# A change to a kernel

A Trainium2 kernel in Tile for eight cores. Each change is traced through the code before it is run; then its result is given, and at the end why.

## The inputs

From the reference program:

~~~python
kernel_name = 'mk_decoder_postln_d1_seqx_r8_d9b96c'
~~~

The reference program's inputs, by name, type and shape, before any split over the cores:

~~~text
x: bfloat16 [1, 1024, 128]
ctx_1024: bfloat16 [1, 6404, 128]
L0_attn_U: bfloat16 [128, 32]
L0_xattn_Wq: bfloat16 [128, 128]
L0_xattn_bq: bfloat16 [128]
L0_xattn_Wk: bfloat16 [128, 128]
L0_xattn_bk: bfloat16 [128]
L0_xattn_Wv: bfloat16 [128, 128]
L0_xattn_bv: bfloat16 [128]
L0_xattn_Wo: bfloat16 [128, 128]
L0_xattn_bo: bfloat16 [128]
L0_ffn_clip_x: bfloat16 [1]
L0_ffn_clip_down: bfloat16 [1]
L0_ffn_w_gate: bfloat16 [352, 128]
L0_ffn_w_up: bfloat16 [352, 128]
L0_ffn_w_down: bfloat16 [128, 352]
~~~

## The kernel

This version passes the check below.

~~~python
import math
import concourse.tile as tile
import concourse.bass as bass
from concourse import mybir
from concourse.masks import make_identity
F32 = mybir.dt.float32
BF = mybir.dt.bfloat16
HF = mybir.dt.float16
I32 = mybir.dt.int32
I8 = mybir.dt.int8
ACT = mybir.ActivationFunctionType
ALU = mybir.AluOpType
AX = mybir.AxisListType
T = 1024
D = 128
S = 6404
H = 16
NT = 50
NL = S - NT * 128
FI = 352
EPS = 1e-5
MAGIC = 12582912.0
QMAX = 127.0
LOGIT_SAFE = 60.0
def input_shard_spec():
    return {}
def kernel(tc, ins, outs):
    nc = tc.nc
    x, ctx, U = ins["x"], ins["ctx_1024"], ins["L0_attn_U"]
    out = outs[0]
    groups = [list(range(8))]
    PE, VE, SC, PO, SP = nc.tensor, nc.vector, nc.scalar, nc.gpsimd, nc.sync
    ET = mybir.EngineType
    with tc.sbuf_pool(name="const", bufs=1) as cp, tc.sbuf_pool(name="work", bufs=1) as wp, \
            tc.sbuf_pool(name="roll", bufs=4) as rp, tc.psum_pool(name="psacc", bufs=1) as pa, \
            tc.manual_schedule(engines={ET.PE, ET.Activation, ET.DVE, ET.SP}):
        def st(shape, dt, name, pool=wp, **kw):
            return pool.tile(shape, dt, name=name, **kw)
        xall = st([128, 8, D], BF, "xall")
        x_v = x[0, :, :].rearrange("(p n) d -> p n d", p=128)
        SP.dma_start(out=xall[:, 0:4, :], in_=x_v[:, 0:4, :])
        u_sb = st([D, 32], BF, "u_sb")
        SC.dma_start(out=u_sb[:], in_=U[:, :])
        SP.dma_start(out=xall[:, 4:8, :], in_=x_v[:, 4:8, :])
        wts = {}
        for nm in ("Wk", "Wq", "Wv", "Wo"):
            wts[nm] = st([D, D], BF, nm)
        cols = st([D, 3], BF, "cols")
        ctx_sb = st([128, NT, D], BF, "ctx_sb")
        ctx_v = ctx[0, 0:NT * 128, :].rearrange("(p n) d -> p n d", p=128)
        chunks = [(c * 4, min(4, NT - c * 4)) for c in range((NT + 3) // 4)]
        bo_row = st([1, D], BF, "bo_row")
        clips = st([1, 2], BF, "clips")
        ctx_l = st([32, D], BF, "ctx_l")
        wg_sb = st([128, 3, D], BF, "wg_sb")
        wu_sb = st([128, 3, D], BF, "wu_sb")
        wd_sb = st([D, FI], BF, "wd_sb")
        def load_w(nm):
            SP.dma_start(out=wts[nm][:], in_=ins["L0_xattn_" + nm][:, :])
        def load_col(i, nm):
            SP.dma_start(out=cols[:, i:i + 1], in_=ins["L0_xattn_" + nm][:].unsqueeze(1))
        def load_ctx(a, b):
            SP.dma_start(out=ctx_sb[:, a:b, :], in_=ctx_v[:, a:b, :])
        load_ctx(0, 4)
        load_w("Wk")
        load_w("Wq")
        load_col(0, "bq")
        load_col(1, "bk")
        load_w("Wv")
        load_ctx(4, 12)
        load_ctx(12, 31)
        load_ctx(31, 50)
        load_w("Wo")
        load_col(2, "bv")
        SP.dma_start(out=ctx_l[0:NL, :], in_=ctx[0, NT * 128:S, :])
        SP.dma_start(out=ctx_l[NL:32, :], in_=ctx[0, S - 32:S - NL, :])
        SP.dma_start(out=bo_row[:], in_=ins["L0_xattn_bo"][:].unsqueeze(0))
        SP.dma_start(out=clips[:, 0:1], in_=ins["L0_ffn_clip_x"][:].unsqueeze(0))
        SP.dma_start(out=clips[:, 1:2], in_=ins["L0_ffn_clip_down"][:].unsqueeze(0))
        for w_sb, nm in ((wg_sb, "w_gate"), (wu_sb, "w_up")):
            w = ins["L0_ffn_" + nm]
            SP.dma_start(out=w_sb[:, 0:2, :], in_=w[0:256, :].rearrange("(c p) d -> p c d", p=128))
            SP.dma_start(out=w_sb[0:96, 2, :], in_=w[256:352, :])
        SP.dma_start(out=wd_sb[:], in_=ins["L0_ffn_w_down"][:, :])
        zrow = st([1, 512], BF, "zrow", cp)
        VE.memset(zrow[:], 0.0)
        SC.preload_act_table_set("natural_log_exp_and_others")
        pid_pe = PE.partition_id()
        eps = st([128, 1], F32, "eps", cp)
        VE.memset(eps[:], EPS)
        identb = st([128, 128], BF, "identb", cp)
        make_identity(nc, identb[:])
        ja = st([96, T], BF, "ja")
        VE.memset(ja[:], -1.0)
        xaug = st([128, 8, D + 1], BF, "xaug")
        PO.memset(xaug[:, :, D:D + 1], 1.0)
        pidx = st([128, 4], I32, "pidx", cp)
        PO.iota(pidx[:], pattern=[[0, 4]], base=0, channel_multiplier=1)
        hidx = st([128, 4], I32, "hidx", cp)
        PO.iota(hidx[:], pattern=[[8, 4]], base=0, channel_multiplier=0)
        VE.tensor_scalar(pidx[:], pidx[:], 24, None, op0=ALU.bitwise_and)
        hmask = st([128, 4], F32, "hmask", cp)
        VE.tensor_tensor(hmask[:], pidx[:], hidx[:], op=ALU.is_equal)
        VE.tensor_scalar(hmask[:], hmask[:], 1.0 / math.sqrt(8.0), None, op0=ALU.mult)
        bidx = st([128, H], I32, "bidx", cp)
        PO.iota(bidx[:], pattern=[[-8, H]], base=0, channel_multiplier=1)
        ident = st([128, 128], F32, "ident", cp)
        ones_row = st([1, 128], F32, "ones_row", cp)
        VE.memset(ones_row[:], 1.0)
        for w_sb in (wg_sb, wu_sb):
            PO.memset(w_sb[96:128, 2, :], 1.0)
        pid_ve = VE.partition_id()
        kT = st([128, NT * 128], HF, "kT")
        vt = st([128, NT, H, 32], HF, "vt")
        u3 = st([D, 3, 32], BF, "u3")
        SC.copy(u3[:], u_sb[:].unsqueeze(1).to_broadcast([D, 3, 32]))
        PO.tensor_copy(xaug[:, :, 0:D], xall[:])
        cmat = st([128, 128], BF, "cmat", cp)
        PO.tensor_scalar(cmat[:], identb[:], -1.0 / D, None, op0=ALU.add)
        bcol = st([128, 2], F32, "bcol", cp)
        PO.tensor_copy(bcol[:, 0:2], cols[:, 0:2])
        bqm = st([128, 4], F32, "bqm", cp)
        PO.tensor_scalar(bqm[:], hmask[:], bcol[:, 0:1], None, op0=ALU.mult)
        vt_odd = vt[:].rearrange("p n (a b h) s -> p n a b h s", a=2, b=2)[:, :, :, 1, :, :]
        def vt_const(a, b):
            PO.memset(vt[:, a:b, :, 24:25], 1.0)
            for i in range(2):
                PO.memset(vt_odd[:, a:b, i, :, 0:16], 0.0)
        vt_const(0, 4)
        PO.tensor_copy(ident[:], identb[:])
        for a, b in ((4, 12), (12, 24), (24, 36), (36, NT)):
            vt_const(a, b)
        def weights(v, g):
            return v[..., 16:25] if g % 2 == 0 else v[..., 0:25]
        def acc_rows(h, g):
            return acc[32 * h:32 * h + (9 if g % 2 == 0 else 25), g // 2, :]
        quads = [slice(32 * j, 32 * j + 32) for j in range(4)]
        def prep_chunk(c, tile3):
            t0, n = chunks[c]
            tp = tile3(0, [128, 4, 128], BF, "tp")
            for i in range(n):
                for q in quads:
                    PE.transpose(tp[q, i, :], ctx_sb[:, t0 + i, q], identb[:])
            cT = st([128, 4, 128], BF, "cT", rp)
            VE.tensor_copy(cT[:, 0:n, :], tp[:, 0:n, :])
            key_max(c - 1, kT[:, t0 * 128 - 512:t0 * 128])
            yield 1
            kp = tile3(1, [128, 4, 128], F32, "kp")
            for q in quads:
                PE.matmul(kp[q, 0:n, :], wts["Wk"][:, q], cT[:, 0:n, :], start=True, stop=True)
            VE.tensor_scalar(kT[:, t0 * 128:(t0 + n) * 128], kp[:, 0:n, :], bcol[:, 1:2], None, op0=ALU.add)
            yield 1
            vp = tile3(2, [128, 4, 128], F32, "vp")
            for i in range(n):
                for q in quads:
                    PE.matmul(vp[q, i, :], cT[:, i, q], wts["Wv"][:], start=True, stop=True)
            VE.tensor_copy(vt[:, t0:t0 + n, :, 16:24], vp[:, 0:n, :].rearrange("p n (h d) -> p n h d", d=8))
            yield 1
        kmx = st([128, len(chunks) + 1], F32, "kmx")
        def key_max(c, keys):
            VE.tensor_reduce(kmx[:, c:c + 1], keys, axis=AX.XY if len(keys.shape) == 3 else AX.X, op=ALU.max,
                             apply_absolute_value=True)
        kl = st([128, 4, 32], HF, "kl")
        vl = st([128, H, 32], HF, "vl")
        def norm_stats(src, name, eps=eps):
            stats = st([128, 6], F32, name + "_st")
            VE.bn_stats(stats[:], src)
            mv = st([128, 2], F32, name + "_mv")
            VE.bn_aggr(mv[:], stats[:])
            rstd = st([128, 2], F32, name + "_rs")
            SC.activation(rstd[:, 0:1], mv[:, 1:2], ACT.Ln, bias=eps[:])
            SC.activation(rstd[:, 1:2], rstd[:, 0:1], ACT.Exp, scale=-0.5)
            return mv, rstd
        def layernorm(dst, src, name, eps=eps):
            mv, rstd = norm_stats(src, name, eps)
            cent = st([128, D], F32, name + "_c")
            VE.tensor_scalar(cent[:], src, mv[:, 0:1], None, op0=ALU.subtract)
            VE.tensor_scalar(dst, cent[:], rstd[:, 1:2], None, op0=ALU.mult)
            return cent, rstd
        acc = pa.tile([128, 3, 128], F32, name="acc")
        PE.matmul(acc[:], zrow[:, 0:128], zrow[:, 0:384], start=True, stop=False, skip_group_check=True)
        o2 = acc[:, 2, :]
        x1 = st([128, D], F32, "x1")
        qb = st([128, 4, 128], HF, "qb")
        with tc.psum_pool(name="ps0", bufs=1) as p0:
            def bank(i, shape, dt, name):
                return p0.tile(shape, dt, name=name, tag="b%d" % i)
            xT = st([128, 8, 128], BF, "xT")
            yc = st([128, 8, 32], BF, "yc")
            ysq = st([128, 8, 32], F32, "ysq")
            nn = st([128, 8], F32, "nn")
            p1 = st([128, 8, 128], BF, "p1")
            tps = [bank(i, [128, 4, 128], BF, "xtp%d" % i) for i in range(2)]
            for n in range(4):
                PE.transpose(tps[0][:, n, :], xall[:, n, :], identb[:])
            VE.tensor_copy(xT[:, 0:4, :], tps[0][:])
            otp = bank(2, [128, 128], BF, "otp")
            PE.transpose(otp[:], xall[:, bass.ds(pid_pe, 1), :].rearrange("p a d -> p (a d)"), identb[:])
            for n in range(4):
                PE.transpose(tps[1][:, n, :], xall[:, 4 + n, :], identb[:])
            xoT = st([128, 128], BF, "xoT")
            SC.copy(xoT[:], otp[:])
            SC.copy(xT[:, 4:8, :], tps[1][:])
            yip = bank(5, [96, 128], F32, "yip")
            ycps = [bank(3 + j, [128, 4, 32], F32, "ycp%d" % j) for j in range(2)]
            yps = [bank(6 - 4 * j, [32, 512], F32, "yp%d" % j) for j in range(2)]
            def y_cols(j):
                for n in range(4):
                    PE.matmul(ycps[j][:, n, :], xT[:, 4 * j + n, :], u_sb[:], start=True, stop=True)
                SC.copy(yc[:, 4 * j:4 * j + 4, :], ycps[j][:])
            def y_norm(j):
                VE.tensor_tensor(ysq[:, 4 * j:4 * j + 4, :], yc[:, 4 * j:4 * j + 4, :], yc[:, 4 * j:4 * j + 4, :], op=ALU.mult)
                VE.tensor_reduce(nn[:, 4 * j:4 * j + 4], ysq[:, 4 * j:4 * j + 4, :], axis=AX.X, op=ALU.add, negate=True)
            yi = st([96, 128], BF, "yi")
            ib = st([96, 128], BF, "ib")
            isq = st([96, 128], F32, "isq")
            PE.matmul(yip[:], u3[:], xoT[:], start=True, stop=True)
            VE.tensor_copy(yi[:], yip[:])
            VE.tensor_tensor(isq[:], yi[:], yi[:], op=ALU.mult)
            VE.tensor_copy(ib[:], isq[:])
            VE.tensor_scalar(ib[0:32, :], yi[0:32, :], 2.0, None, op0=ALU.mult)
            VE.tensor_tensor(ib[64:96, :], isq[64:96, :], ib[64:96, :], op=ALU.subtract)
            y_cols(0)
            PE.matmul(yps[0][:], u_sb[:], xT[:, 0:4, :], start=True, stop=True)
            SC.copy(ja[0:32, 0:512], yps[0][:])
            y_norm(0)
            y_cols(1)
            PE.matmul(yps[1][:], u_sb[:], xT[:, 4:8, :], start=True, stop=True)
            SC.copy(ja[0:32, 512:1024], yps[1][:])
            y_norm(1)
            dps = [bank(j, [128, 4, 128], F32, "dp%d" % j) for j in range(2)]
            ap = bank(2, [128, D + 1], F32, "ap")
            wqp = bank(3, [128, 128], F32, "wqp")
            PE.matmul(wqp[:], cmat[:], wts["Wq"][:], start=True, stop=True)
            ctp = bank(5, [128, 4, 128], BF, "ctp")
            apT = bank(3, [128, 128], F32, "apT")
            for n in range(8):
                if n == 4:
                    for i in range(4):
                        PE.transpose(ctp[:, i, :], ctx_sb[:, i, :], identb[:])
                PE.matmul(dps[n // 4][:, n % 4, :], ja[:, n * 128:n * 128 + 128], ib[:], start=True, stop=True)
            wq32 = st([128, 128], F32, "wq32")
            VE.tensor_copy(wq32[:], wqp[:])
            wq16 = st([128, 128], HF, "wq16")
            VE.tensor_copy(wq16[:], wq32[:])
            xqp = bank(4, [128, 128], F32, "xqp")
            PE.matmul(xqp[:], xoT[:], wq16[:], start=True, stop=True)
            cT0 = st([128, 4, 128], BF, "cT", rp)
            VE.tensor_copy(cT0[:], ctp[:])
            xq_own = st([128, 128], F32, "xq_own")
            VE.tensor_copy(xq_own[:], xqp[:])
            for n in range(8):
                SC.activation(p1[:, n, :], dps[n // 4][:, n % 4, :], ACT.Exp, bias=nn[:, n:n + 1])
                PE.matmul(ap[:], p1[:, n, :], xaug[:, n, :], start=(n == 0), stop=(n == 7))
                PE.matmul(apT[:], xaug[:, n, 0:D], p1[:, n, :], start=(n == 0), stop=(n == 7))
            ckp = bank(6, [128, 512], F32, "ckp")
            PE.matmul(ckp[:], wts["Wk"][:], cT0[:], start=True, stop=True)
            apTs = st([128, 128], F32, "apTs")
            SC.copy(apTs[:], apT[:])
            qrp = bank(1, [128, 128], F32, "qrp")
            PE.matmul(qrp[:], apTs[:], wq32[:], start=True, stop=True)
            cvp = bank(4, [128, 4, 128], F32, "cvp")
            for i in range(4):
                PE.matmul(cvp[:, i, :], cT0[:, i, :], wts["Wv"][:], start=True, stop=True)
            den = ap[:, D:D + 1]
            h1 = st([128, D], F32, "h1")
            VE.scalar_tensor_tensor(h1[:], xall[:, bass.ds(pid_ve, 1), :].rearrange("p a d -> p (a d)"), den, ap[:, 0:D],
                                    op0=ALU.mult, op1=ALU.add)
            r1 = st([128, 2], F32, "r1")
            VE.reciprocal(r1[:, 0:1], den)
            st1 = st([128, 6], F32, "st1")
            VE.bn_stats(st1[:], h1[:])
            VE.tensor_tensor(r1[:, 1:2], r1[:, 0:1], r1[:, 0:1], op=ALU.mult)
            mv1 = st([128, 2], F32, "mv1")
            VE.bn_aggr(mv1[:], st1[:])
            rs1 = st([128, 3], F32, "rs1")
            SC.activation(rs1[:, 0:1], mv1[:, 1:2], ACT.Ln, bias=eps[:], scale=r1[:, 1:2])
            SC.activation(rs1[:, 1:2], rs1[:, 0:1], ACT.Exp, scale=-0.5)
            SC.activation(kT[:, 0:512], ckp[:], ACT.Identity, bias=bcol[:, 1:2])
            qrow = st([128, 128], HF, "qrow")
            VE.scalar_tensor_tensor(qrow[:], qrp[:], r1[:, 0:1], xq_own[:], op0=ALU.mult, op1=ALU.add)
            dg = st([128, 128], HF, "dg")
            VE.tensor_scalar(dg[:], identb[:], rs1[:, 1:2], None, op0=ALU.mult)
            qps = [bank(3 + 2 * i, [128, 128], F32, "qp%d" % i) for i in range(2)]
            for i in range(2):
                PE.matmul(qps[i][:], qrow[:], dg[:], start=True, stop=True)
            VE.scalar_tensor_tensor(qb[:, 0:2, :], qps[0][:].unsqueeze(1).to_broadcast([128, 2, 128]), bcol[:, 0:1],
                                    hmask[:, 0:2].unsqueeze(2).to_broadcast([128, 2, 128]), op0=ALU.add, op1=ALU.mult)
            for h in (2, 3):
                SC.activation(qb[:, h, :], qps[1][:], ACT.Identity, scale=hmask[:, h:h + 1], bias=bqm[:, h:h + 1])
            VE.tensor_copy(vt[:, 0:4, :, 16:24], cvp[:].rearrange("p n (h d) -> p n h d", d=8))
            VE.tensor_tensor(rs1[:, 2:3], rs1[:, 1:2], r1[:, 0:1], op=ALU.mult)
            VE.tensor_scalar(x1[:], h1[:], mv1[:, 0:1], rs1[:, 2:3], op0=ALU.subtract, op1=ALU.mult)
        pp = None
        def ps_p(shape, dt, name):
            return pp.tile(shape, dt, name=name, tag="prep", bufs=1)
        def prep_any(i, shape, dt, name):
            return ps_p(shape, dt, name)
        def prep_left():
            VE.memset(kl[:], 0.0)
            VE.memset(vl[:], 0.0)
            tp = ps_p([128, 32], BF, "tpl")
            PE.transpose(tp[:], ctx_l[:], identb[0:32, 0:32])
            cT = st([128, 32], BF, "cTl")
            VE.tensor_copy(cT[:], tp[:])
            yield 1
            kp = ps_p([128, 32], F32, "kpl")
            PE.matmul(kp[:], wts["Wk"][:], cT[:], start=True, stop=True)
            for g in range(4):
                r = slice(32 * g, 32 * g + 32)
                VE.tensor_scalar(kl[r, g, :], kp[r, :], bcol[r, 1:2], None, op0=ALU.add)
            yield 1
            vp = ps_p([128, 128], F32, "vpl")
            for g in range(4):
                PE.matmul(vp[32 * g:32 * g + 32, :], cT[:], wts["Wv"][:], start=True, stop=True)
            for g in range(4):
                r = slice(32 * g, 32 * g + NL)
                VE.tensor_copy(vl[r, 4 * g:4 * g + 4, 16:24],
                               vp[r, 32 * g:32 * g + 32].rearrange("p (h d) -> p h d", d=8))
                VE.memset(vl[r, 4 * g:4 * g + 4, 24:25], 1.0)
            key_max(len(chunks), kl[:])
            yield 1
        wqT = {}
        wsc = {}
        def prep_ffn_in(nm, w_sb):
            amax = st([128, 3], F32, "amax_" + nm)
            VE.tensor_reduce(amax[:], w_sb[:], axis=AX.X, op=ALU.max, apply_absolute_value=True)
            sc = st([128, 3], F32, "sc_" + nm)
            VE.tensor_scalar(sc[:], amax[:], 1.0 / QMAX, None, op0=ALU.mult)
            inv = st([128, 3], F32, "inv_" + nm)
            VE.reciprocal(inv[:], sc[:])
            wsc[nm] = sc
            yield 1
            qi = st([128, 3, D], F32, "qi_" + nm)
            qib = st([128, 3, D], BF, "qib_" + nm)
            for c in range(3):
                VE.tensor_scalar(qi[:, c, :], w_sb[:, c, :], inv[:, c:c + 1], MAGIC, op0=ALU.mult, op1=ALU.add)
            VE.tensor_scalar(qib[:], qi[:], MAGIC, None, op0=ALU.subtract)
            VE.memset(qib[96:128, 2, :], 0.0)
            yield 1
            yield 1
            wp_ = ps_p([128, 3, 128], BF, "wp_" + nm)
            for c in range(3):
                for q in quads:
                    PE.transpose(wp_[q, c, :], qib[:, c, q], identb[:])
            wqT[nm] = st([128, 3, 128], BF, "wqT_" + nm)
            VE.tensor_copy(wqT[nm][:], wp_[:])
            yield 1
        wdT = st([128, 2, 3, 128], BF, "wdT")
        def prep_ffn_out():
            amd = st([128, 1], F32, "amd")
            VE.tensor_reduce(amd[:], wd_sb[:], axis=AX.X, op=ALU.max, apply_absolute_value=True)
            scd = st([128, 1], F32, "scd")
            VE.tensor_scalar(scd[:], amd[:], 1.0 / QMAX, None, op0=ALU.mult)
            invd = st([128, 1], F32, "invd")
            VE.reciprocal(invd[:], scd[:])
            qd = st([128, FI], F32, "qd")
            wds = st([128, 384], F32, "wds")
            wdh = st([128, 2, 384], BF, "wdh")
            VE.tensor_scalar(qd[:], wd_sb[:], invd[:], MAGIC, op0=ALU.mult, op1=ALU.add)
            yield 1
            VE.memset(wds[:, FI:], 0.0)
            VE.tensor_scalar(wds[:, 0:FI], qd[:], MAGIC, scd[:], op0=ALU.subtract, op1=ALU.mult)
            VE.tensor_copy(wdh[:, 0, :], wds[:])
            yield 1
            VE.tensor_tensor(wdh[:, 1, :], wds[:], wdh[:, 0, :], op=ALU.subtract)
            yield 1
            for i in range(2):
                wdp = ps_p([128, 3, 128], BF, "wdp%d" % i)
                for c in range(3):
                    for j, q in enumerate(quads):
                        PE.transpose(wdp[q, c, :], wdh[:, i, c * 128 + 32 * j:c * 128 + 32 * j + 32], identb[:])
                VE.tensor_copy(wdT[:, i, :, :], wdp[:])
                yield 1
        sgl = st([1, 2, 128], F32, "sgl")
        x1b = st([128, D], F32, "x1b")
        def prep_rows():
            sg = st([1, 2], F32, "sg")
            SC.activation(sg[:], clips[:], ACT.Exp, scale=-1.0)
            yield 1
            VE.tensor_scalar(sg[:], sg[:], 1.0, QMAX, op0=ALU.add, op1=ALU.mult)
            VE.reciprocal(sg[:], sg[:])
            for i in range(2):
                VE.tensor_scalar(sgl[:, i, :], ones_row[:], sg[:, i:i + 1], None, op0=ALU.mult)
            bvw = st([128, 128], BF, "bvw")
            VE.tensor_copy(bvw[:], cols[:, 2:3].to_broadcast([128, 128]))
            ones_rowb = st([1, 128], BF, "ones_rowb")
            VE.memset(ones_rowb[:], 1.0)
            yield 1
            yield 1
            bp = ps_p([128, 128], F32, "bvo")
            PE.matmul(bp[:], bvw[:], wts["Wo"][:], start=True, stop=False)
            PE.matmul(bp[:], ones_rowb[:], bo_row[:], start=False, stop=True)
            VE.tensor_tensor(x1b[:], bp[:], x1[:], op=ALU.add)
            yield 1
            wc = st([128, D], F32, "wc")
            both = ((x1b, x1b[:]), (wc, wts["Wo"][:]))
            m = st([128, 2], F32, "m")
            for i, (_, src) in enumerate(both):
                VE.tensor_reduce(m[:, i:i + 1], src, axis=AX.X, op=ALU.add)
            VE.tensor_scalar(m[:], m[:], 1.0 / D, None, op0=ALU.mult)
            for i, (dst, src) in enumerate(both):
                VE.tensor_scalar(dst[:], src, m[:, i:i + 1], None, op0=ALU.subtract)
            yield 1
            VE.tensor_copy(wo2[:, 0, :], wc[:])
            VE.tensor_tensor(wo2[:, 1, :], wc[:], wo2[:, 0, :], op=ALU.subtract)
            yield 1
            add_x1b()
            yield 1
        def add_x1b():
            PE.matmul(o2, ident[:], x1b[:], start=False, stop=False, skip_group_check=True)
        wo2 = st([128, 2, D], BF, "wo2")
        def steps():
            for c in range(1, len(chunks)):
                yield from prep_chunk(c, prep_any)
            yield from prep_bound()
        flag = st([1, 1], I32, "flag")
        def prep_bound():
            blk = st([128, H], F32, "blk")
            VE.tensor_scalar(bidx[:], bidx[:], -8, None, op0=ALU.bitwise_and)
            VE.tensor_scalar(blk[:], bidx[:], 0, None, op0=ALU.is_equal)
            qabs = st([128, 128], F32, "qabs")
            VE.tensor_reduce(qabs[:], qb[:].rearrange("p h q -> p q h"), axis=AX.X, op=ALU.max, apply_absolute_value=True)
            kmax = st([128, 1], F32, "kmax")
            key_max(len(chunks) - 1, kT[:, 512 * (len(chunks) - 1):])
            VE.tensor_reduce(kmax[:], kmx[:], axis=AX.X, op=ALU.max)
            VE.tensor_scalar(blk[:], blk[:], kmax[:], None, op0=ALU.mult)
            yield 1
            bnp = ps_p([H, 128], F32, "bnp")
            PE.matmul(bnp[:], blk[:], qabs[:], start=True, stop=True)
            bnd = st([H, 1], F32, "bnd")
            VE.tensor_reduce(bnd[:], bnp[:], axis=AX.X, op=ALU.max)
            yield 1
            bnt = ps_p([1, H], F32, "bnt")
            PE.transpose(bnt[:], bnd[:], ident[0:H, 0:H])
            bn1 = st([1, 1], F32, "bn1")
            VE.tensor_reduce(bn1[:], bnt[:], axis=AX.X, op=ALU.max)
            VE.tensor_scalar(flag[:], bn1[:], LOGIT_SAFE, None, op0=ALU.is_gt)
            yield 1
        def steps2():
            yield from prep_left()
            yield from prep_ffn_in("g", wg_sb)
            yield from prep_ffn_in("u", wu_sb)
            yield from prep_ffn_out()
            yield from prep_rows()
        accs = st([128, 2, 128], F32, "accs")
        with tc.psum_pool(name="ps1", bufs=1, reuse_waits="tile") as p1_:
            pp = p1_
            def ps_s(shape, dt, name):
                return pp.tile(shape, dt, name=name, tag="s", bufs=2)
            spt = [ps_s([128, 3, 512], F32, "sp"), ps_s([128, 3, 512], F32, "sp")]
            units = [(t, g) for t in range(NT) for g in range(4)]
            left_at = 29
            units.insert(3 * left_at, None)
            batches = [units[i:i + 3] for i in range(0, len(units), 3)]
            batches[-1:] = [batches[-1][:2], batches[-1][2:]]
            def attend_first(bt):
                pt = st([128, 3, 4, 128], BF, "pt", rp)
                for j in range(2):
                    for i, (t, g) in enumerate(bt):
                        r = slice(32 * g, 32 * g + 32)
                        PE.matmul(spt[j][:, i, 0:256], kT[r, t * 128:t * 128 + 128], qb[r, 2 * j:2 * j + 2, :], start=True, stop=True)
                    SC.activation(pt[:, :, 2 * j:2 * j + 2, :], spt[j][:, :, 0:256].rearrange("p u (h q) -> p u h q", h=2), ACT.Exp)
                return pt
            def attend(bt):
                pt = st([128, 3, 4, 128], BF, "pt", rp)
                sp_ = ps_s([128, 3, 512], F32, "sp")
                for i, u in enumerate(bt):
                    if u is None:
                        for g in range(4):
                            PE.matmul(sp_[32 * g:32 * g + 32, i, :], kl[:, g, :], qb[:], start=True, stop=True)
                    else:
                        t, g = u
                        r = slice(32 * g, 32 * g + 32)
                        PE.matmul(sp_[:, i, :], kT[r, t * 128:t * 128 + 128], qb[r, :, :], start=True, stop=True)
                n = len(bt)
                SC.activation(pt[:, 0:n, :, :], sp_[:, 0:n, :], ACT.Exp)
                return pt
            def gather(bt, pt):
                for i, u in enumerate(bt):
                    if u is None:
                        todo_ = [(g, weights(vl[:, 4 * g:4 * g + 4, :], g)) for g in range(4)]
                    else:
                        todo_ = [(u[1], weights(vt[:, u[0], 4 * u[1]:4 * u[1] + 4, :], u[1]))]
                    for g, v in todo_:
                        for h in range(4):
                            PE.matmul(acc_rows(h, g), v[:, h, :], pt[:, i, h, :],
                                      start=False, stop=False, skip_group_check=True)
            def attend_shifted(late):
                def scores(keys, w, dst):
                    sa, sb = ps_s([128, 3, 512], F32, "sqa"), ps_s([128, 3, 512], F32, "sqb")
                    for g in range(4):
                        r = slice(32 * g, 32 * g + 32)
                        for h in range(4):
                            o = sa[:, g, h * w:h * w + w] if g < 3 else sb[:, 0, h * w:h * w + w]
                            PE.matmul(o, qb[r, h, :], keys(r, g), start=True, stop=True)
                    for g in range(4):
                        o = sa[:, g, 0:4 * w] if g < 3 else sb[:, 0, 0:4 * w]
                        VE.tensor_reduce(dst[:, 4 * g:4 * g + 4], o.rearrange("p (h k) -> p h k", h=4), axis=AX.X, op=ALU.max)
                mx = st([128, H], F32, "mx")
                mt = st([128, H], F32, "mt")
                scores(lambda r, g: kl[r, g, :], 32, mx)
                kst = st([128, 128], HF, "kst")
                vst = st([128, H, 32], HF, "vst")
                VE.memset(vst[:], 0.0)
                with tc.For_i(0, NT, 1) as t:
                    VE.tensor_copy(kst[:], kT[:, bass.ds(t * 128, 128)])
                    scores(lambda r, g: kst[r, :], 128, mt)
                    VE.tensor_tensor(mx[:], mx[:], mt[:], op=ALU.max)
                mpad = st([128, 4, 32], F32, "mpad")
                VE.memset(mpad[:], 0.0)
                VE.tensor_scalar(mpad[:, :, 0:4], mx[:].rearrange("p (g k) -> p g k", k=4), -1.0, None, op0=ALU.mult)
                mtp = ps_p([128, 128], F32, "mtp")
                PE.transpose(mtp[:], mpad[:].rearrange("p g j -> p (g j)"), ident[:])
                mT = st([128, 128], BF, "mT")
                VE.tensor_copy(mT[:], mtp[:])
                kmask = st([128, 4], F32, "kmask")
                VE.tensor_reduce(kmask[:], ident[:].rearrange("p (g j) -> p j g", j=32)[:, 0:4, :], axis=AX.X, op=ALU.add)
                rows = st([128, 4, 128], BF, "rows")
                VE.tensor_tensor(rows[:], mT[:].unsqueeze(1).to_broadcast([128, 4, 128]),
                                 kmask[:].unsqueeze(2).to_broadcast([128, 4, 128]), op=ALU.mult)
                ones = st([128, 128], BF, "ones")
                VE.memset(ones[:], 1.0)
                lone = st([128, 4, 32], BF, "lone")
                VE.memset(lone[:], 0.0)
                for g in range(4):
                    VE.memset(lone[32 * g:32 * g + 32, g, :], 1.0)
                PE.matmul(acc[:], zrow[:, 0:128], zrow[:, 0:384], start=True, stop=False, skip_group_check=True)
                add_x1b()
                pf = st([128, 3, 4, 128], BF, "pf")
                def collect(units_, pv, v):
                    for i, g in units_:
                        for h in range(4):
                            PE.matmul(acc_rows(h, g), weights(v[:, 4 * g + h, :], g), pv[:, i, h, :],
                                      start=False, stop=False, skip_group_check=True)
                sl_ = ps_s([128, 3, 512], F32, "sfl")
                for g in range(4):
                    PE.matmul(sl_[32 * g:32 * g + 32, 0, :], kl[:, g, :], qb[:], start=True, stop=False)
                    PE.matmul(sl_[32 * g:32 * g + 32, 0, :], lone[:, g, :], rows[:], start=False, stop=True)
                SC.activation(pf[:, 0, :, :], sl_[:, 0, :], ACT.Exp)
                collect([(0, g) for g in range(4)], pf, vl)
                with tc.For_i(0, NT, 1) as t:
                    VE.tensor_copy(kst[:], kT[:, bass.ds(t * 128, 128)])
                    VE.tensor_copy(vst[:, :, 16:25], vt[:, bass.ds(t, 1), :, 16:25].rearrange("p a h d -> p (a h) d"))
                    for gs in ((0, 1, 2), (3,)):
                        sf = ps_s([128, 3, 512], F32, "sf")
                        for i, g in enumerate(gs):
                            r = slice(32 * g, 32 * g + 32)
                            PE.matmul(sf[:, i, :], kst[r, :], qb[r, :, :], start=True, stop=False)
                            PE.matmul(sf[:, i, :], ones[r, :], rows[r, :, :], start=False, stop=True)
                        SC.activation(pf[:, 0:len(gs), :, :], sf[:, 0:len(gs), :], ACT.Exp)
                        collect(list(enumerate(gs)), pf, vst)
                VE.memset(qb[:], 0.0)
                VE.memset(vt[:], 0.0)
                for pt in late:
                    VE.memset(pt[:], 0.0)
            pend = []
            main, todo = steps(), steps2()
            left = 1
            unsafe = None
            for b, bt in enumerate(batches):
                pend.append((bt, attend(bt) if b else attend_first(bt)))
                if b >= 2:
                    gather(*pend.pop(0))
                if b in (0, left_at, left_at + 2):
                    continue
                if b % 3 != 2 and left is not None:
                    left = next(main, None)
                    if left is None:
                        unsafe = nc.values_load(flag[0:1, 0:1], min_val=0, max_val=1)
                else:
                    next(todo, None)
            for _ in todo:
                pass
            assert left is None
            with tc.If(unsafe > 0):
                attend_shifted([p[1] for p in pend])
            for p in pend:
                gather(*p)
            for g in range(2):
                VE.tensor_copy(accs[:, g, :], acc[:, g, :])
        with tc.psum_pool(name="ps2", bufs=1, reuse_waits="tile") as p2:
            def bk(i, shape, dt, name):
                return p2.tile(shape, dt, name=name, tag="t%d" % i)
            warm = bk(2, [128, 512], F32, "warm")
            def keep_warm(n, w=256):
                for _ in range(n):
                    PE.matmul(warm[:, 0:w], kT[:, 0:128], kT[:, 0:w], start=True, stop=True)
            op_ = [bk((0, 6)[g], [128, 4, 2, 16], F32, "op%d" % g) for g in range(2)]
            for g in range(2):
                PE.transpose(op_[g][:], accs[:, g, :], ident[:])
            keep_warm(3)
            rden = st([128, 2, 4, 2], F32, "rden")
            on = st([128, 2, 2, 4, 8], F32, "on")
            for g in range(2):
                VE.reciprocal(rden[:, g, :, :], op_[g][:, :, :, 8])
            for g in range(2):
                VE.tensor_tensor(on[:, g, :, :, :].rearrange("p b h d -> p h b d"), op_[g][:, :, :, 0:8],
                                 rden[:, g, :, :].unsqueeze(3).to_broadcast([128, 4, 2, 8]), op=ALU.mult)
            oTp = bk(1, [128, 128], F32, "oTp")
            PE.transpose(oTp[:], on[:].rearrange("p g b h d -> p (g b h d)"), ident[:])
            keep_warm(2)
            keep_warm(1, 128)
            oT = st([128, 2, 128], BF, "oT")
            VE.tensor_copy(oT[:, 0, :], oTp[:])
            VE.tensor_tensor(oT[:, 1, :], oTp[:], oT[:, 0, :], op=ALU.subtract)
            for i, j in ((0, 0), (0, 1), (1, 0)):
                PE.matmul(o2, oT[:, i, :], wo2[:, j, :], start=False, stop=False, skip_group_check=True)
            keep_warm(7)
            mv2, rs2 = norm_stats(o2, "ln2")
            lmc = st([128, 1], F32, "lmc")
            VE.tensor_reduce(lmc[:], o2, axis=AX.X, op=ALU.max, apply_absolute_value=True)
            lm0 = st([128, 1], F32, "lm0")
            VE.tensor_tensor(lm0[:], lmc[:], rs2[:, 1:2], op=ALU.mult)
            x2 = st([128, D], F32, "x2")
            VE.tensor_scalar(x2[:], o2, rs2[:, 1:2], None, op0=ALU.mult)
            SC.preload_act_table_set("silu_and_others")
            m_all = [st([1, 8], F32, "m_all%d" % i) for i in range(2)]
            y_all = [st([64, 8, D], BF, "y_all%d" % i) for i in range(2)]
            with tc.collective(replica_groups=groups, sems=4,
                               shared_outs=[m_all[0][:], m_all[1][:], y_all[0][:], y_all[1][:]]) as cc:
                def chip_max(lm, i, b0, meanwhile=None):
                    lp = bk(b0, [1, 128], F32, "lp%d" % i)
                    PE.transpose(lp[:], lm, ident[:])
                    if meanwhile is not None:
                        meanwhile()
                    keep_warm(7)
                    l1 = st([1, 1], F32, "l1%d" % i)
                    VE.tensor_reduce(l1[:], lp[:], axis=AX.X, op=ALU.max)
                    inc = cc.remote_dma_broadcast_einops(m_all[i][:], l1[:], remote_sem=cc.sems[i], repeat="R p c -> S p (R c)")
                    cc.wait_inc(cc.sems[i], inc, acquire=[m_all[i][:]])
                    bp = bk(b0 + 0, [128, 8], F32, "bp%d" % i)
                    PE.matmul(bp[:], sgl[:, i, :], m_all[i][:], start=True, stop=True)
                    keep_warm(5)
                    gm = st([128, 2], F32, "gm%d" % i)
                    VE.tensor_reduce(gm[:, 0:1], bp[:], axis=AX.X, op=ALU.max)
                    VE.reciprocal(gm[:, 1:2], gm[:, 0:1])
                    return gm[:, 0:1], gm[:, 1:2]
                x2T = st([128, 128], F32, "x2T")
                def turn():
                    x2p = bk(5, [128, 128], F32, "x2p")
                    PE.transpose(x2p[:], x2[:], ident[:])
                    SC.copy(x2T[:], x2p[:])
                s_x, i_x = chip_max(lm0[:], 0, 3, turn)
                xq8 = st([128, 128], I8, "xq8")
                VE.tensor_scalar(xq8[:], x2T[:], i_x, None, op0=ALU.mult)
                xq = st([128, 128], BF, "xq")
                VE.tensor_copy(xq[:], xq8[:])
                cg = st([128, 3], F32, "cg")
                VE.tensor_scalar(cg[:], wsc["g"][:], s_x, None, op0=ALU.mult)
                cu = st([128, 3], F32, "cu")
                VE.tensor_scalar(cu[:], wsc["u"][:], s_x, None, op0=ALU.mult)
                gps, ups = [], []
                for c in range(3):
                    gp = bk((0, 1, 4)[c], [128, 128], F32, "gp%d" % c)
                    PE.matmul(gp[:], wqT["g"][:, c, :], xq[:], start=True, stop=True)
                    gps.append(gp)
                    up = bk((5, 6, 3)[c], [128, 128], F32, "up%d" % c)
                    PE.matmul(up[:], wqT["u"][:, c, :], xq[:], start=True, stop=True)
                    ups.append(up)
                keep_warm(10)
                sl = st([128, 3, 128], F32, "sl")
                hh = st([128, 3, 128], F32, "hh")
                for c in range(3):
                    SC.activation(sl[:, c, :], gps[c][:], ACT.Silu, scale=cg[:, c:c + 1])
                    VE.scalar_tensor_tensor(hh[:, c, :], sl[:, c, :], cu[:, c:c + 1], ups[c][:], op0=ALU.mult, op1=ALU.mult)
                SC.preload_act_table_set("natural_log_exp_and_others")
                lm1 = st([128, 1], F32, "lm1")
                VE.tensor_reduce(lm1[:], hh[:], axis=AX.XY, op=ALU.max, apply_absolute_value=True)
                s_h, i_h = chip_max(lm1[:], 1, 3)
                x2i = st([128, D], F32, "x2i")
                PO.tensor_tensor(x2i[:], x2[:], i_h.to_broadcast([128, D]), op=ALU.mult)
                h8 = st([128, 3, 128], I8, "h8")
                hq = st([128, 3, 128], BF, "hq")
                dnp = bk(0, [128, 128], F32, "dnp")
                SC.activation(h8[:, 2, :], hh[:, 2, :], ACT.Copy, scale=i_h)
                SC.copy(hq[:, 2, :], h8[:, 2, :])
                for c in range(2):
                    VE.tensor_scalar(h8[:, c, :], hh[:, c, :], i_h, None, op0=ALU.mult)
                for c in range(2):
                    VE.tensor_copy(hq[:, c, :], h8[:, c, :])
                e3 = st([128, 1], F32, "e3")
                VE.tensor_scalar(e3[:], i_h, i_h, EPS, op0=ALU.mult, op1=ALU.mult)
                PE.matmul(dnp[:], ident[:], x2i[:], start=True, stop=False)
                for c in (0, 2, 1):
                    for i in range(2):
                        PE.matmul(dnp[:], hq[:, c, :], wdT[:, i, c, :], start=False, stop=(c == 1 and i == 1))
                yo = st([128, D], BF, "yo")
                layernorm(yo[:], dnp[:], "ln3", e3)
                halves = [slice(0, 64), slice(64, 128)]
                incs = [cc.remote_dma_broadcast_einops(y_all[i][:], yo[q, :], remote_sem=cc.sems[2 + i], repeat="R p f -> S p R f")
                        for i, q in enumerate(halves)]
                for i, q in enumerate(halves):
                    cc.wait_inc(cc.sems[2 + i], incs[i], acquire=[y_all[i][:]])
            out_v = out[0, :, :].rearrange("(p r) f -> p r f", r=8)
            SP.dma_start(out=out_v[halves[0]], in_=y_all[0][:])
            SC.dma_start(out=out_v[halves[1]], in_=y_all[1][:])
~~~

## The check

Each version is built for the chip and then run in the instruction-level simulator with its race detector on. The run must end, and the outputs must be finite and agree with the reference within bounds. A version can fail by a data race, a semaphore race, a deadlock, NaN or inf, wrong values, a read of memory that it has not written, or a refusal by the build. The simulator fills memory that was never written with NaN and refuses most reads of bytes that still belong to an earlier tile. Tile gives a tile its slot at its first write; tiles of one tag take their slots in the order in which the code first writes them, while other ready work may be reordered; a deadlock over slots is found when the kernel is built. The race detector takes semaphore waits and drains, with what follows from them, as order. Queue order serves between TensorE's matmuls and transposes, except in the row-tile case below; on another engine it does not order a compute instruction's write after an earlier compute instruction's read, whatever the distance. It also counts as data races, when nothing orders them, two engines on one PSUM bank and 32-partition quadrant, reads included; two matmuls from different row tiles of one tiling mode into one bank and quadrant; and two Pool instructions in which different Q7 cores both read or both write the same 16 partitions, the cores being counted from each operand's start partition. A wait on an engine's compute instruction covers its earlier compute instructions. Most reads of SBUF or PSUM bytes last written under another tensor's name are refused, padding included.

## Change 1, to the kernel above

~~~diff
--- before.py
+++ after.py
@@ -162,21 +162,14 @@
                              apply_absolute_value=True)
         kl = st([128, 4, 32], HF, "kl")
         vl = st([128, H, 32], HF, "vl")
-        def norm_stats(src, name, eps=eps):
-            stats = st([128, 6], F32, name + "_st")
-            VE.bn_stats(stats[:], src)
-            mv = st([128, 2], F32, name + "_mv")
-            VE.bn_aggr(mv[:], stats[:])
+        def rms(src, name, eps):
+            sq = st([128, D], F32, name + "_sq")
+            var = st([128, 1], F32, name + "_var")
+            SC.activation(sq[:], src, ACT.Square, accum_out=var[:])
             rstd = st([128, 2], F32, name + "_rs")
-            SC.activation(rstd[:, 0:1], mv[:, 1:2], ACT.Ln, bias=eps[:])
+            SC.activation(rstd[:, 0:1], var[:], ACT.Ln, bias=eps[:], scale=1.0 / D)
             SC.activation(rstd[:, 1:2], rstd[:, 0:1], ACT.Exp, scale=-0.5)
-            return mv, rstd
-        def layernorm(dst, src, name, eps=eps):
-            mv, rstd = norm_stats(src, name, eps)
-            cent = st([128, D], F32, name + "_c")
-            VE.tensor_scalar(cent[:], src, mv[:, 0:1], None, op0=ALU.subtract)
-            VE.tensor_scalar(dst, cent[:], rstd[:, 1:2], None, op0=ALU.mult)
-            return cent, rstd
+            return rstd
         acc = pa.tile([128, 3, 128], F32, name="acc")
         PE.matmul(acc[:], zrow[:, 0:128], zrow[:, 0:384], start=True, stop=False, skip_group_check=True)
         o2 = acc[:, 2, :]
@@ -231,11 +224,11 @@
             dps = [bank(j, [128, 4, 128], F32, "dp%d" % j) for j in range(2)]
             ap = bank(2, [128, D + 1], F32, "ap")
             wqp = bank(3, [128, 128], F32, "wqp")
-            PE.matmul(wqp[:], cmat[:], wts["Wq"][:], start=True, stop=True)
             ctp = bank(5, [128, 4, 128], BF, "ctp")
             apT = bank(3, [128, 128], F32, "apT")
             for n in range(8):
                 if n == 4:
+                    PE.matmul(wqp[:], cmat[:], wts["Wq"][:], start=True, stop=True)
                     for i in range(4):
                         PE.transpose(ctp[:, i, :], ctx_sb[:, i, :], identb[:])
                 PE.matmul(dps[n // 4][:, n % 4, :], ja[:, n * 128:n * 128 + 128], ib[:], start=True, stop=True)
@@ -244,15 +237,18 @@
             wq16 = st([128, 128], HF, "wq16")
             VE.tensor_copy(wq16[:], wq32[:])
             xqp = bank(4, [128, 128], F32, "xqp")
-            PE.matmul(xqp[:], xoT[:], wq16[:], start=True, stop=True)
             cT0 = st([128, 4, 128], BF, "cT", rp)
             VE.tensor_copy(cT0[:], ctp[:])
             xq_own = st([128, 128], F32, "xq_own")
-            VE.tensor_copy(xq_own[:], xqp[:])
             for n in range(8):
                 SC.activation(p1[:, n, :], dps[n // 4][:, n % 4, :], ACT.Exp, bias=nn[:, n:n + 1])
                 PE.matmul(ap[:], p1[:, n, :], xaug[:, n, :], start=(n == 0), stop=(n == 7))
-                PE.matmul(apT[:], xaug[:, n, 0:D], p1[:, n, :], start=(n == 0), stop=(n == 7))
+                if n == 2:
+                    PE.matmul(xqp[:], xoT[:], wq16[:], start=True, stop=True)
+                    VE.tensor_copy(xq_own[:], xqp[:])
+                for m in ((n - 3,) if n < 7 else (4, 5, 6, 7)):
+                    if m >= 0:
+                        PE.matmul(apT[:], xaug[:, m, 0:D], p1[:, m, :], start=(m == 0), stop=(m == 7))
             ckp = bank(6, [128, 512], F32, "ckp")
             PE.matmul(ckp[:], wts["Wk"][:], cT0[:], start=True, stop=True)
             apTs = st([128, 128], F32, "apTs")
@@ -365,13 +361,16 @@
             yield 1
             VE.tensor_tensor(wdh[:, 1, :], wds[:], wdh[:, 0, :], op=ALU.subtract)
             yield 1
-            for i in range(2):
-                wdp = ps_p([128, 3, 128], BF, "wdp%d" % i)
-                for c in range(3):
-                    for j, q in enumerate(quads):
-                        PE.transpose(wdp[q, c, :], wdh[:, i, c * 128 + 32 * j:c * 128 + 32 * j + 32], identb[:])
-                VE.tensor_copy(wdT[:, i, :, :], wdp[:])
-                yield 1
+            wdp = ps_p([128, 3, 128], F32, "wdp")
+            for c in range(3):
+                for j, q in enumerate(quads):
+                    for i in range(2):
+                        PE.matmul(wdp[q, c, :], wdh[:, i, c * 128 + 32 * j:c * 128 + 32 * j + 32], cmat[:],
+                                  start=(i == 0), stop=(i == 1))
+            VE.tensor_copy(wdT[:, 0, :, :], wdp[:])
+            VE.tensor_tensor(wdT[:, 1, :, :], wdp[:], wdT[:, 0, :, :], op=ALU.subtract)
+            yield 1
+            yield 1
         sgl = st([1, 2, 128], F32, "sgl")
         x1b = st([128, D], F32, "x1b")
         def prep_rows():
@@ -607,7 +606,7 @@
             for i, j in ((0, 0), (0, 1), (1, 0)):
                 PE.matmul(o2, oT[:, i, :], wo2[:, j, :], start=False, stop=False, skip_group_check=True)
             keep_warm(7)
-            mv2, rs2 = norm_stats(o2, "ln2")
+            rs2 = rms(o2, "ln2", eps)
             lmc = st([128, 1], F32, "lmc")
             VE.tensor_reduce(lmc[:], o2, axis=AX.X, op=ALU.max, apply_absolute_value=True)
             lm0 = st([128, 1], F32, "lm0")
@@ -686,7 +685,8 @@
                     for i in range(2):
                         PE.matmul(dnp[:], hq[:, c, :], wdT[:, i, c, :], start=False, stop=(c == 1 and i == 1))
                 yo = st([128, D], BF, "yo")
-                layernorm(yo[:], dnp[:], "ln3", e3)
+                rs3 = rms(dnp[:], "ln3", e3)
+                VE.tensor_scalar(yo[:], dnp[:], rs3[:, 1:2], None, op0=ALU.mult)
                 halves = [slice(0, 64), slice(64, 128)]
                 incs = [cc.remote_dma_broadcast_einops(y_all[i][:], yo[q, :], remote_sem=cc.sems[2 + i], repeat="R p f -> S p R f")
                         for i, q in enumerate(halves)]
~~~

### Trace

1. Hunks in order.
 - `norm_stats` and `layernorm` become `rms`: ScalarE Square with `accum_out=var`, then Ln with `scale=1.0 / D`, then Exp. New SBUF tiles are `_sq` [128,128] F32 and `_var` [128,1] F32.
 - The `wqp` matmul (tag b3) moves to n == 4 of the `dps` loop.
 - The `xqp` matmul (tag b4) and the `xq_own` copy move to n == 2 of the exp loop. The `apT` matmuls (tag b3) are delayed by three trips, with a tail at n == 7.
 - `prep_ffn_out`: two bf16 transpose tiles become one F32 `wdp` [128,3,128] (tag prep). It is filled by matmuls against `cmat`, then split into `wdT[:,0]` and `wdT[:,1]`.
 - ln2 uses `rms(o2, ...)`. ln3 uses `rms(dnp[:], ...)`, and `yo` is scaled straight from `dnp`.

2. Names. After the diff, does anything still call `norm_stats` or `layernorm`? The only callers were ln2 and ln3, both replaced. `mv2` had no reader: `x2` is `VE.tensor_scalar(x2[:], o2, rs2[:, 1:2], ...)`. The loop variable `m` is local to `kernel`, and `prep_rows` assigns its own `m`, so nothing is captured.

3. Tag b3. First-write order in the old code is ycp0, wqp, apT, qp0. In the new code ycp0 is written in `y_cols(0)`, wqp at n == 4 of the `dps` loop, apT at n == 3 of the exp loop, and qp0 later. The order is the same. wqp's slot needs ycp0's reader `SC.copy(yc[...])`, issued well before. apT's slot needs `VE.tensor_copy(wq32[:], wqp[:])`, whose only input is the wqp matmul, earlier on the PE queue. No cycle forms.

4. Tag b4: ycp1, xqp, cvp. PE runs dps 0..7, then ap(0), ap(1), ap(2), then xqp, which waits for `wq16`. VectorE's queue holds wq32, wq16, cT0, xq_own. cT0 waits for the ctp transposes, which PE issued at n == 4, before any ap matmul. xq_own waits for xqp, and VectorE has nothing ahead of it that needs a later PE instruction. cvp, first written after the loop, waits for the xq_own copy. All edges point backwards in the code, so manual order cannot block here.

5. apT trips. n=0 gives m=-3, skipped, as are n=1 and n=2. n=3 gives m=0 with start; n=4, 5, 6 give 1, 2, 3; n=7 gives 4, 5, 6, 7 with stop at 7. All eight terms appear once. Each `p1[:, m, :]` was written by the ACT exp of trip m ≤ n. Could the interleaved groups clear each other's bits? ap is in b2, xqp in b4 and apT in b3. Each tile is padded to its own bank, and the Trainium skill's PSUM page limits the `first_mm` clear to the bank written. The groups are separate.

6. `wdp` arithmetic. lhsT is `wdh[:, i, 32 columns]`, K=128 and M=32; rhs is `cmat` [128,128]. The output is 32×128 at partitions q, which matches `wdp[q, c, :]`. cmat is `identb - 1/128`: entries are 127/128 on the diagonal and -1/128 off it, both exact in bf16. The result is the transposed down weight with its mean over the 128 outputs removed. hi and lo parts add in F32, and `wdT[:,0]` plus the residual `wdT[:,1]` keeps about 16 bits. The padded columns FI..383 of wdh are zero, so their rows come out zero as before.

7. `wdp` accumulation. For c=0, j=0: i=0 start, i=1 stop; then j=1, up to j=3; then c=1, j=0 starts again. That last start clears bits of bank × quadrant 0, but the c=0 group there has already had its second matmul, and data is not cleared. No two groups are open at once in one quadrant. All operands span 128 rows, so there are no differing row tiles. Size is 3·128·4 = 1536 B, inside one bank; acc 1 + s 6 + prep 1 = 8 banks.

8. `wdp` readers. `VE.tensor_copy(wdT[:, 0, ...], wdp[:])`, then `VE.tensor_tensor(wdT[:, 1, ...], wdp[:], wdT[:, 0, ...])`: one PSUM input and one SBUF input, legal for VectorE. Both output planes are written before the `dnp` matmuls. The old loop yielded twice and the new code yields twice, so the step count of `todo` holds. The `cmat` tile lies in the const pool, open to the end.

9. ln2 value. Does dropping the mean matter? `o2` holds zero, `x1b` (mean subtracted in `prep_rows`) and oT times `wo2`, whose source `wc` is centred. `acc_rows` touches `g // 2` in {0,1}, so plane 2 is free of attention sums. The fallback restarts acc and calls `add_x1b()` again. The mean is therefore rounding size, and sum/128 equals the variance. The old code already formed `x2` without subtracting a mean.

10. ln3 value. dnp = `x2i` + hq·wdT. x2 is centred and scaled per row; wdT rows are centred by step 6. The mean is again only rounding. `Ln(var/128 + e3)` uses the same e3 as before, and `yo = dnp·rstd` follows.

11. New bank sharing. At ln2, ACT Square reads `o2` and VectorE `tensor_reduce(lmc, o2)` has no data dependence on it; both read one bank and all quadrants. Two engines reading at once is a collision. The dependency tracker of the framework serialises any same-bank pair of two engines within a tensor, and both access the tile `acc`; so the reduce waits for Square. `x2` depends on rs2 in addition. At ln3, `yo` reads dnp only after rs3, which follows Square. The PE `keep_warm` writes go to tag t2, another bank.

12. ScalarE legality. Square reads F32 PSUM and writes SBUF `sq` and `var`; an ACTIVATE can give an accumulator output, and the Trainium skill's activation-table page says it adds the results along the free dim. `var` is then Ln's input, a tracked tile dependence on the same engine. Whether Square sits in the preloaded set is not printed; the load pass places a load where one is needed, costing only time. `accum_out` as a keyword is not used elsewhere in the kernel, so its acceptance by the builder is not shown by the code; nothing printed speaks against it.

13. Weighing. No slot order changes, no group clash and no unwritten read was found, and the centring identities hold. The riskiest new access is ScalarE reading `o2` beside VectorE's `lmc` reduce on one bank; same-tensor bank serialisation closes it. A lesser risk is the accumulator's build or its numeric form. The forecast is a pass.

Verdict before the run: it passes the check (chance of passing: 85 in 100).

### Result

The version passed the check.

## Why change 1 passed

A near version deadlocked:

~~~text
concourse.bass_interp.DeadlockException: Deadlock detected!
Tile tp_1801 (needed by I-1802, InstMatmult from kernel.py::143) is waiting for a slot of tag 'prep' of pool 'ps1' (bufs=1); all of that tag's slots are held by wdp_1766.
If the tiles on a line above must be live at the same time, raise bufs= for their tag or give some of them another tag.
Core 0, ins I-1803, InstMatmult from kernel.py::143 deadlocked waiting for instruction I-1802, InstMatmult from kernel.py::143 to start in instruction I-1803
Core 0, ins I-1804, InstMatmult from kernel.py::143 deadlocked waiting for instruction I-1802, InstMatmult from kernel.py::143 to start in instruction I-1804
[cut]
~~~

From that version to this one:

~~~diff
--- before.py
+++ after.py
@@ -368,8 +368,7 @@
                         PE.matmul(wdp[q, c, :], wdh[:, i, c * 128 + 32 * j:c * 128 + 32 * j + 32], cmat[:],
                                   start=(i == 0), stop=(i == 1))
-                if c == 1:
-                    yield 1
             VE.tensor_copy(wdT[:, 0, :, :], wdp[:])
             VE.tensor_tensor(wdT[:, 1, :, :], wdp[:], wdT[:, 0, :, :], op=ALU.subtract)
+            yield 1
             yield 1
         sgl = st([1, 2, 128], F32, "sgl")
~~~

The easiest place to break is the single `prep` slot: `ps_p` asks for `tag="prep", bufs=1`, and `steps()` and `steps2()` share it in turns. A generator may not give up its turn to a step that opens another `prep` tile before its own tile has had all its accesses.

This version does so. After `wdp = ps_p(...)` the three trips of `c`, the copy to `wdT[:, 0, :, :]` and the subtraction to `wdT[:, 1, :, :]` all run before the first `yield 1`. Two yields follow, as many as the removed loop had.

The near version yielded at `if c == 1:`. By count, `wdp` starts on the 15th `next(todo, None)`, at b = 47, after 30 steps of `main`. The next step, at b = 48, opens chunk 11 with `tp = tile3(0, ...)`. Its transpose stands on the PE queue ahead of `wdp`'s c = 2 matmuls. `tp` needs the slot, and `wdp` releases it only after all its accessors, of which the c = 2 matmuls, and the two reads that need them, come behind `tp`. The message says this: `tp_1801` waits for tag 'prep', "all of that tag's slots are held by wdp_1766". That I-1803 and I-1804 are further transposes of the same `tp` is likely.

The rule of the one slot comes from the code and the message. That `tp` cannot be overtaken rests on `manual_schedule` listing PE.

On a chip. No chip run of this version is shown, and a pass in the simulator leaves that open.

The trace in hindsight. The forecast was right, but the trace never tested the risk the near version exposes. Steps 3 and 4 check slots only for `b3` and `b4`; step 8 counts the yields ("the new code yields twice", correct) but not that both stand after the last access to `wdp`; and step 13 names the `o2` reads as riskiest instead. The deciding step is absent.

Recounted: the `apT` trips give eight terms, `wdp` takes 1536 B, and the banks are 1 + 6 + 1 = 8.

The result settles step 12's doubt, which rested on the unseen builder: `accum_out` is accepted and its sum is right within bounds. It also shows no conflict reported on `o2` in the simulator.

To carry over. When a change rewrites a tile's fill inside one of two interleaved generators that share a tag with `bufs=1`, check that no `yield` falls between the tile's first write and its last read.
